# Moving start-up work from GpSimd and ScalarE to VectorE (weight remainders, one first-run product, the rounded down-projection weights) and delaying the last group's logits in the first expert block

A Trainium2 kernel in raw Bass, reviewed for correctness before it was run.

## The reference

~~~python
import numpy as np
import jax
import jax.numpy as jnp
def _softmax(x, axis=-1):
    return jax.nn.softmax(x, axis=axis)
def _gelu(x):
    return jax.nn.gelu(x, approximate=True)
def _silu(x):
    return jax.nn.silu(x)
def _sigmoid(x):
    return jax.nn.sigmoid(x)
def _layernorm(x, axis=-1, eps=1e-05):
    m = jnp.mean(x, axis=axis, keepdims=True)
    v = jnp.var(x, axis=axis, keepdims=True)
    return (x - m) / jnp.sqrt(v + eps)
def _scatter_add(tgt, idx, src, axis=0):
    return tgt.at[idx].add(src)
def _segment_sum(src, seg, n):
    return jax.ops.segment_sum(src, seg, n)
kernel_name = 'mk_sandwich_d1_jaxref_r8_87afa9'
def setup_inputs(seed: int=0):
    np.random.seed(seed)
    _w = jnp.asarray
    def _L0_attn_setup():
        import jax, jax.numpy as jnp
        import numpy as np
        from jax import lax
        D_MODEL = 128
        N_HEADS = 8
        D_HEAD = 64
        D_INNER = N_HEADS * D_HEAD
        B, T = (4, 512)
        LN_EPS = 1e-05
        NORM_EPS = 1e-12
        key = jax.random.key(seed)
        ks = jax.random.split(key, 6)
        s_proj = (2.0 / (D_MODEL + D_INNER)) ** 0.5
        x = jax.random.normal(ks[0], (B, T, D_MODEL), jnp.float32)
        Wq = jax.random.normal(ks[1], (D_MODEL, D_INNER), jnp.float32) * s_proj
        Wk = jax.random.normal(ks[2], (D_MODEL, D_INNER), jnp.float32) * s_proj
        Wv = jax.random.normal(ks[3], (D_MODEL, D_INNER), jnp.float32) * s_proj
        Wa = jax.random.normal(ks[4], (D_MODEL, D_INNER), jnp.float32) * s_proj
        ba = jnp.full((D_INNER,), 3.0, jnp.float32)
        Wo = jax.random.normal(ks[5], (D_INNER, D_MODEL), jnp.float32) * s_proj
        gamma = jnp.ones((D_MODEL,), jnp.float32)
        beta = jnp.zeros((D_MODEL,), jnp.float32)
        return {'x': x, 'Wq': Wq, 'Wk': Wk, 'Wv': Wv, 'Wa': Wa, 'ba': ba, 'Wo': Wo, 'gamma': gamma, 'beta': beta}
    _L0_attn_in = _L0_attn_setup()
    def _L0_ffn_setup():
        import jax, jax.numpy as jnp
        import numpy as np
        B, S, D = (1, 256, 128)
        E, K, F = (8, 2, 176)
        NS = 2
        SCALE = 2.5
        def _swiglu_mlp(x, wg, wu, wd):
            return jax.nn.silu(x @ wg) * (x @ wu) @ wd
        key = jax.random.key(seed)
        ks = jax.random.split(key, 8)
        s = 0.02
        return {'hidden_states': jax.random.normal(ks[0], (B, S, D), jnp.float32), 'gate_w': jax.random.normal(ks[1], (E, D), jnp.float32) * s, 'w_gate': jax.random.normal(ks[2], (E, D, F), jnp.float32) * s, 'w_up': jax.random.normal(ks[3], (E, D, F), jnp.float32) * s, 'w_down': jax.random.normal(ks[4], (E, F, D), jnp.float32) * s, 'sw_gate': jax.random.normal(ks[5], (D, F * NS), jnp.float32) * s, 'sw_up': jax.random.normal(ks[6], (D, F * NS), jnp.float32) * s, 'sw_down': jax.random.normal(ks[7], (F * NS, D), jnp.float32) * s}
    _L0_ffn_in = _L0_ffn_setup()
    _d = {'L0_attn_x': _L0_attn_in['x'], 'L0_attn_Wq': _L0_attn_in['Wq'], 'L0_attn_Wk': _L0_attn_in['Wk'], 'L0_attn_Wv': _L0_attn_in['Wv'], 'L0_attn_Wa': _L0_attn_in['Wa'], 'L0_attn_ba': _L0_attn_in['ba'], 'L0_attn_Wo': _L0_attn_in['Wo'], 'L0_attn_gamma': _L0_attn_in['gamma'], 'L0_attn_beta': _L0_attn_in['beta'], 'L0_ffn_gate_w': _L0_ffn_in['gate_w'], 'L0_ffn_w_gate': _L0_ffn_in['w_gate'], 'L0_ffn_w_up': _L0_ffn_in['w_up'], 'L0_ffn_w_down': _L0_ffn_in['w_down'], 'L0_ffn_sw_gate': _L0_ffn_in['sw_gate'], 'L0_ffn_sw_up': _L0_ffn_in['sw_up'], 'L0_ffn_sw_down': _L0_ffn_in['sw_down']}
    _x0 = _d['L0_attn_x']
    _d['L0_attn_x'] = jax.random.normal(jax.random.fold_in(jax.random.key(seed), 1), (8, 1024, 128), dtype=_x0.dtype)
    del _x0
    return _d
def reference(L0_attn_x, L0_attn_Wq, L0_attn_Wk, L0_attn_Wv, L0_attn_Wa, L0_attn_ba, L0_attn_Wo, L0_attn_gamma, L0_attn_beta, L0_ffn_gate_w, L0_ffn_w_gate, L0_ffn_w_up, L0_ffn_w_down, L0_ffn_sw_gate, L0_ffn_sw_up, L0_ffn_sw_down):
    def _L0_attn_ref(x, Wq, Wk, Wv, Wa, ba, Wo, gamma, beta):
        import jax, jax.numpy as jnp
        import numpy as np
        from jax import lax
        D_MODEL = 128
        N_HEADS = 8
        D_HEAD = 64
        D_INNER = N_HEADS * D_HEAD
        B, T = (4, 512)
        LN_EPS = 1e-05
        NORM_EPS = 1e-12
        Bx, Tx, _ = x.shape
        residual = x
        mu = jnp.mean(x, axis=-1, keepdims=True)
        var = jnp.var(x, axis=-1, keepdims=True)
        xn = (x - mu) / jnp.sqrt(var + LN_EPS) * gamma + beta
        def heads(y):
            return jnp.moveaxis(y.reshape(Bx, Tx, N_HEADS, D_HEAD), 1, 0)
        q = heads(xn @ Wq)
        k = heads(xn @ Wk)
        v = heads(xn @ Wv)
        alpha = jax.nn.sigmoid(heads(xn @ Wa + ba))
        knorm = jnp.linalg.norm(k, axis=-1, keepdims=True)
        k = k / jnp.maximum(knorm, NORM_EPS)
        def step(S, inp):
            q_t, k_t, v_t, a_t = inp
            S = a_t[..., None] * S + k_t[..., None] * v_t[..., None, :]
            o_t = jnp.einsum('bhji,bhj->bhi', S, q_t)
            return (S, o_t)
        S0 = jnp.zeros((Bx, N_HEADS, D_HEAD, D_HEAD), x.dtype)
        _, outs = lax.scan(step, S0, (q, k, v, alpha))
        out = jnp.moveaxis(outs, 0, 1).reshape(Bx, Tx, D_INNER) @ Wo
        return out + residual
    def _L0_ffn_ref(hidden_states, gate_w, w_gate, w_up, w_down, sw_gate, sw_up, sw_down):
        import jax, jax.numpy as jnp
        import numpy as np
        B, S, D = (1, 256, 128)
        E, K, F = (8, 2, 176)
        NS = 2
        SCALE = 2.5
        def _swiglu_mlp(x, wg, wu, wd):
            return jax.nn.silu(x @ wg) * (x @ wu) @ wd
        identity = hidden_states
        x = hidden_states.reshape(-1, hidden_states.shape[-1])
        T = x.shape[0]
        logits = x.astype(jnp.float32) @ gate_w.astype(jnp.float32).T
        scores = jax.nn.softmax(logits, axis=-1)
        topk_w, topk_i = jax.lax.top_k(scores, K)
        topk_w = topk_w / (topk_w.sum(-1, keepdims=True) + 1e-20) * SCALE
        combine = jnp.zeros((T, E), jnp.float32).at[jnp.arange(T)[:, None], topk_i].set(topk_w)
        g = jax.nn.silu(jnp.einsum('td,edf->etf', x, w_gate)) * jnp.einsum('td,edf->etf', x, w_up)
        expert_out = jnp.einsum('etf,efd->etd', g, w_down)
        y = jnp.einsum('te,etd->td', combine, expert_out).astype(x.dtype)
        y = y.reshape(identity.shape)
        return y + _swiglu_mlp(identity, sw_gate, sw_up, sw_down)
    x = L0_attn_x
    x = x + _layernorm(_L0_attn_ref(_layernorm(x, axis=-1), L0_attn_Wq, L0_attn_Wk, L0_attn_Wv, L0_attn_Wa, L0_attn_ba, L0_attn_Wo, L0_attn_gamma, L0_attn_beta), axis=-1)
    x = x + _layernorm(_L0_ffn_ref(_layernorm(x, axis=-1), L0_ffn_gate_w, L0_ffn_w_gate, L0_ffn_w_up, L0_ffn_w_down, L0_ffn_sw_gate, L0_ffn_sw_up, L0_ffn_sw_down), axis=-1)
    return x
_drawn_inputs = setup_inputs
def setup_inputs(seed=0):
    import zlib
    import numpy as np
    out = dict(_drawn_inputs(seed))
    spreads = {'L0_attn_ba': (3.0, 0.2), 'L0_attn_gamma': (1.0, 0.2), 'L0_attn_beta': (0.0, 0.1)}
    factors = {}
    for name, (base, spread) in spreads.items():
        noise = np.random.default_rng([zlib.crc32(name.encode()), seed]).standard_normal(out[name].shape)
        drawn = base * np.exp(spread * noise) if base else spread * noise
        out[name] = jnp.asarray(drawn.astype(out[name].dtype))
    for name, factor in factors.items():
        out[name] = (out[name] * factor).astype(out[name].dtype)
    return out
~~~

## The kernel before

This version passed the check below.

Parts that the change does not touch are left out, as marked.

~~~python
import concourse.bass as bass
from concourse import mybir
from contextlib import ExitStack
F32 = mybir.dt.float32
F32R = mybir.dt.float32r
U32 = mybir.dt.uint32
ALU = mybir.AluOpType
ACT = mybir.ActivationFunctionType
AX = mybir.AxisListType
B, SEQ, D = 8, 1024, 128
H, DH = 8, 64
P = 128
NT = 4
GT = NT * P
NG = B * SEQ // GT
NP_ = H // 2
SEQ_GROUPS = SEQ // GT
E, F, NS, TOPK, SCALE = 8, 176, 2, 2, 2.5
EF = E * F
FT = EF // P
SF = F * NS
FTILES = [(t, P) for t in range(FT)] + [(FT, P), (FT + 1, P), (FT + 2, SF - 2 * P)]
NF = len(FTILES)
LAG = 3
SPLIT = NF - 2
LN_EPS, NORM_EPS = 1e-5, 1e-12
LEVELS = [0, 1, 2, 4, 8, 16, 32, 64]
BLOCKS = LEVELS.index(16)
BANK = {l: 1 - l % 2 for l in range(1, len(LEVELS))}
T_AT = {2: 0, 4: 256, 8: 384, 16: 448, 32: 480, 64: 496, 128: 504}
# ... lines 31 to 108 left out
class Link:
    def __init__(self, engine, sem):
        self.engine, self.sem, self.n = engine, sem, 0
    def __call__(self, instruction):
        self.n += 1
        instruction.then_inc(self.sem, 1)
        self.engine.wait_ge(self.sem, self.n)
class Norms:
    def __init__(self, nc, s, st, mv, ve, rs, half):
# ... lines 118 to 140 left out
def build(nc, x, Wq, Wk, Wv, Wa, ba, Wo, gamma, beta, gate_w, w_gate, w_up, w_down, sw_gate, sw_up, sw_down,
# ... lines 142 to 145 left out
    with top:
        def sbuf(ctx, name, shape, dt=F32):
            return ctx.enter_context(nc.sbuf_tensor(name, shape, dt))
        def sem(name):
            return top.enter_context(nc.semaphore(name))
        def clear(engine, used):
            for s in used.all:
                engine.sem_clear(s)
        X = sbuf(top, "X", [P, NG * NT, D])
        LG = sbuf(top, "LG", [P, NG * NT, E])
        ident = sbuf(top, "ident", [P, P])
        ST = sbuf(top, "ST", [P, 2, NT, 6])
        MV = sbuf(top, "MV", [P, 2, NT, 2])
        VE = sbuf(top, "VE", [P, 2, NT])
        RS = sbuf(top, "RS", [P, 2, NT])
        HALF = sbuf(top, "HALF", [P, NT * H])
        XHAT = sbuf(top, "XHAT", [P, NT, D])
        XH2 = sbuf(top, "XH2", [P, NT, D])
        OSUM = sbuf(top, "OSUM", [P, NT, D])
        X1 = sbuf(top, "X1", [P, 2, NT, D])
        OT = sbuf(top, "OT", [P, NP_, GT])
        WO = sbuf(top, "WO", [P, NP_, D])
        XT2 = sbuf(top, "XT2", [P, GT])
        GW = sbuf(top, "GW", [P, E])
        GUH = sbuf(top, "GUH", [P, 2, EF + SF], F32R)
        GUR = sbuf(top, "GUR", [P, 2, EF + SF])
        WD = sbuf(top, "WD", [P, NF, D])
        RANK = sbuf(top, "RANK", [P, E])
        CHT = sbuf(top, "CHT", [P, NT, 2 * E])
        CH = sbuf(top, "CH", [P, NT, E], F32R)
        W8 = [sbuf(top, f"W8_{i}", [P, NT, E]) for i in range(4)]
        R1 = [sbuf(top, f"R1_{i}", [P, NT, 1]) for i in range(4)]
        LMAX = sbuf(top, "LMAX", [P, NG * NT, 1])
        XTMP = sbuf(top, "XTMP", [P, GT])
        XH = sbuf(top, "XH", [P, 2, GT], F32R)
        XL = sbuf(top, "XL", [P, 2, GT], F32R)
# ... lines 182 to 207 left out
        PARTS = 5
        def route(link, part, g, done):
# ... lines 210 to 235 left out
            else:
# ... lines 237 to 241 left out
                nc.vector.tensor_copy(CHT[:, :, 0:E], CH[:, :, :].bitcast(F32))
                nc.vector.tensor_tensor(CHT[:, :, E:], one, CH[:, :, :].bitcast(F32), ALU.subtract).then_inc(done, 1)
        def centre(link, tiles, done):
            link(nc.vector.tensor_reduce(LMAX[:, tiles, :], LG[:, tiles, :], AX.X, ALU.max))
            n = tiles.stop - tiles.start
            nc.vector.tensor_tensor(LG[:, tiles, :], LG[:, tiles, :], LMAX[:, tiles, :].broadcast_to([P, n, E]), ALU.subtract).then_inc(done, 1)
        BUT_LAST, LAST = slice(0, (NG - 1) * NT), slice((NG - 1) * NT, NG * NT)
        att = ExitStack()
        with att:
            WH = sbuf(att, "WH", [P, 4, H * DH], F32R)
            WL = sbuf(att, "WL", [P, 4, H * DH], F32R)
            BA = sbuf(att, "BA", [P, NP_])
            GB = sbuf(att, "GB", [P, 2])
            MASK = sbuf(att, "MASK", [P, 4, P], U32)
            X1N = sbuf(att, "X1N", [P, NT, D])
            Q0 = sbuf(att, "Q0", [P, 2, 2, GT])
            Q = sbuf(att, "Q", [P, NP_, 2, GT])
            K = sbuf(att, "K", [P, NP_, GT])
            KSQ = sbuf(att, "KSQ", [P, 2, GT])
            N2 = sbuf(att, "N2", [P, NT, H])
            RN = sbuf(att, "RN", [P, NT, H])
            AL = sbuf(att, "AL", [P, NP_, GT])
            TT = sbuf(att, "TT", [P, NP_, GT])
            V = sbuf(att, "V", [P, NT, H * DH])
            AT = sbuf(att, "AT", [P, 2, NT * 2, P])
            KTOK = sbuf(att, "KTOK", [P, 2, NT, P])
            S = sbuf(att, "S", [P, NP_, NT + 1, P])
            RAW = Q[:, :, 0, :]
            L = [att.enter_context(nc.psum_tensor(f"L{i}", [P, 2 * NT * P], F32)) for i in range(2)]
            PJ = [att.enter_context(nc.psum_tensor(f"PJ{i}", [P, GT], F32)) for i in range(2)]
            OB = [att.enter_context(nc.psum_tensor(f"OB{i}", [P, GT], F32)) for i in range(2)]
            def take_input(act, s, got, slot):
                nc.scalar.activation(XTMP[:, :], got, ACT.Identity, scale=GB[:, 0:1], bias=GB[:, 1:2]).then_inc(s.xn_tmp, 1)
                act.wait_ge(s.xn_tmp, 1)
                nc.scalar.activation(XH[:, slot, :], XTMP[:, :], ACT.Copy).then_inc(s.xh_ready, 1)
            def input_remainder(pool, s, slot):
                pool.wait_ge(s.xh_ready, 1)
                nc.gpsimd.tensor_tensor(XL[:, slot, :], XTMP[:, :], XH[:, slot, :].bitcast(F32), ALU.subtract).then_inc(s.xl_ready, 1)
            A = [AttentionSems(lambda name: sem(f"a{i}_{name}")) for i in range(2)]
            with nc.Block() as block:
                s = A[0]
                @block.sync
                def _(sp):
                    sp.dma_start(X[:, 0:NT, :], x_g[:, 0, :, :]).then_inc(load_first, 16)
                    for i, w in enumerate((Wq, Wk, Wv, Wa)):
                        sp.dma_start(RAW[:, i, :], w).then_inc(load_w, 16)
                    sp.dma_start(ident[:, :], c_ident).then_inc(load_c, 16)
                    with nc.allow_non_contiguous_dma(reason="small vectors put on partitions"):
# ... lines 290 to 299 left out
                    sp.dma_start(RANK[:, :], c_rank).then_inc(load_ffn, 16)
                    sp.dma_start(WD[:, 0:FT, :], w_down.rearrange("e f d -> (e f) d").rearrange("(t p) d -> p t d", p=P)).then_inc(load_ffn, 16)
                    sp.dma_start(WD[:, FT:FT + 2, :], sw_down[0:2 * P, :].rearrange("(t p) d -> p t d", p=P)).then_inc(load_ffn, 16)
                    sp.dma_start(WD[0:SF - 2 * P, FT + 2, :], sw_down[2 * P:SF, :]).then_inc(load_ffn, 16)
                    sp.wait_ge(load_c, 7 * 16)
                @block.gpsimd
                def _(pool):
                    nc.gpsimd.memset(HALF[:, :], -0.5).then_inc(s.q_one, 1)
                    nc.gpsimd.memset(Q0[:, :, :, :], 0.0)
                    pool.wait_ge(s.q_one, 1)
                    norm = norms(s)
                    norm.roots(pool, 1, [0])
                    norm.roots(pool, 2, [0])
                    pool.wait_ge(s.act_evac, 1)
                    nc.gpsimd.tensor_tensor(WL[:, :, :], RAW, WH[:, :, :].bitcast(F32), ALU.subtract).then_inc(s.q_up, 1)
                    input_remainder(pool, s, 0)
                @block.scalar
                def _(act):
                    act.wait_ge(load_w, 4 * 16)
                    nc.scalar.activation(WH[:, :, :], RAW, ACT.Copy).then_inc(s.act_evac, 1)
                    act.wait_ge(s.xt_done, 1)
                    take_input(act, s, OB[1][:, :], 0)
                @block.tensor
                def _(pe):
# ... lines 324 to 326 left out
                        last = nc.tensor.transpose(OB[1][:, t * P:(t + 1) * P], XHAT[:, t, :], ident[:, :])
                    last.then_inc(s.xt_done, 1)
                @block.vector
                def _(v):
                    link, norm = Link(v, s.link), norms(s)
                    v.wait_ge(load_first, 16)
                    x1 = lambda t: X1[:, 0, t, :]
                    link(norm(v, link, 1, lambda t: group_tile(0, t), x1))
                    norm(v, link, 2, x1, lambda t: XHAT[:, t, :]).then_inc(s.xhat_ready, 1)
            FIRST = [[], [("k", 2), ("q", 2), ("a", 2)], [("k", 3)], [("q", 3)], [("a", 3)], [("v", 0), ("v", 1)], [("v", 2), ("v", 3)], []]
            BETWEEN = [("r", 0), ("r", 1), ("t", 0)]
            SECOND = [[("x", 0)], [("l", 0)], [("k", 4)], [("q", 4)], [("a", 4)], [("k", 5), ("q", 5)], [("a", 5), ("n", 0)], [("n", 1)]]
            END = [("n", 2), ("n", 3), ("r", 2), ("r", 3)]
            NEXT = [it for it in sum(SECOND, []) + END if it[0] in "kqan"]
            NL = len(LEVELS)
            def attention_block(g, hf, start=False, first=False, final=False):
                s, other = A[hf], A[1 - hf]
                left_out = lambda it: first and it[0] in "xl" or final and (it in NEXT or it[0] == "t") or start and it not in NEXT
                items = [it for it in sum(FIRST, []) + BETWEEN + sum(SECOND, []) + END if not left_out(it)]
                at_item = {it: i for i, it in enumerate(items)}
                taken = [sum(1 for w, _ in items[:i + 1] if (w == "v") == (items[i][0] == "v")) for i in range(len(items))]
                taken_sem = lambda i: s.v_scaled if items[i][0] == "v" else s.act_evac
                evac = lambda *item: taken[at_item[item]]
                lv = lambda c, l, i: (c * NL + l) * 2 + i + 1
                up = lambda c, l, i: (c * (NL - 1) + l - 1) * 2 + i + 1
# ... lines 352 to 354 left out
                with nc.Block() as block:
# ... lines 356 to 359 left out
                    def _(pe):
                        def item(kind, n):
# ... lines 362 to 382 left out
                            elif kind == "l":
                                pe.wait_ge(s.act_evac, evac("x", 0))
                                for t in range(NT):
                                    last = nc.tensor.matmul(bank[:, t * E:(t + 1) * E], XT2[:, t * P:(t + 1) * P], GW[:, :],
# ... lines 387 to 392 left out
                        def level(c, l, i):
                            p, sz = 2 * c + i, LEVELS[l]
                            if l == 0:
                                if c:
                                    pe.wait_ge(s.act_evac, evac("q", p))
                                    pe.wait_ge(s.s_step, NT * (i + 1))
                            elif l == 1:
                                if c:
                                    pe.wait_ge(s.q_one, i + 1)
                                pe.wait_ge(s.merged, mg(c, 0, i))
                            else:
                                pe.wait_ge(s.q_up, uq(c, l - 1, i))
                                pe.wait_ge(s.k_up, up(c, l - 1, i))
                                if 2 < l < BLOCKS + 2:
# ... lines 407 to 445 left out
                        def key_values(c, i):
                            p = 2 * c + i
                            pe.wait_ge(s.act_evac, evac("r", p))
                            for t in range(NT):
                                last = nc.tensor.matmul(L[i][:, t * P:(t + 1) * P], KTOK[:, i, t, :],
# ... lines 451 to 498 left out
                    def _(act):
                        def item(kind, n):
# ... lines 501 to 511 left out
                            elif kind == "q":
                                if not start:
                                    act.wait_ge(s.lv_done, lv(n // 2 - 1, 0, n % 2))
                                    if n >= NP_:
                                        act.wait_ge(s.q_one, n - NP_ + 1)
                                for h in range(2):
                                    rows = slice(h * DH, (h + 1) * DH)
# ... lines 519 to 530 left out
                            else:
                                last = nc.scalar.activation(KTOK[:, n % 2, :, :].rearrange("p t k -> p (t k)"), bank[:, :], ACT.Copy)
                            last.then_inc(s.act_evac, 1)
                        def place(c, l):
                            sz = LEVELS[l]
# ... lines 536 to 543 left out
                        def take_outputs(c, i):
                            act.wait_ge(s.o_done, 2 * c + i + 1)
                            nc.scalar.activation(OT[:, 2 * c + i, :], OB[i][:, :], ACT.Copy).then_inc(s.ot_ready, 1)
                        def last_update(c, i):
                            p = 2 * c + i
# ... lines 549 to 557 left out
                        if not first:
                            nc.scalar.activation(OT[:, NP_ - 1, :], OB[1][:, :], ACT.Copy).then_inc(s.ot_last, 1)
                        for l in range(NL):
                            if l == 2 and not final:
# ... lines 562 to 574 left out
                        for l in range(NL):
# ... lines 576 to 582 left out
                            if l < 2:
                                take_outputs(0, l)
                                if final:
                                    act.wait_ge(load_ffn, 8 * 16)
                                    nc.scalar.activation(GUH[:, l, :], GUR[:, l, :], ACT.Copy)
                        for it in END[:-2]:
                            item(*it)
                        for i in range(2):
                            last_update(1, i)
                            item("r", 2 + i)
                        for i in range(2 if final else 1):
                            take_outputs(1, i)
                    @block.gpsimd
                    def _(pool):
                        def first_runs(p):
                            pool.wait_ge(s.act_evac, evac("a", p))
                            if p >= NP_ and not start:
                                pool.wait_ge(s.o_done, p - NP_ + 1)
                            nc.gpsimd.tensor_tensor(Q[:, p % NP_, :, :], Q0[:, p % 2, :, :],
                                                    AL[:, p % NP_, :].unsqueeze(1).broadcast_to([P, 2, GT]), ALU.mult).then_inc(s.q_one, 1)
                        def gate_products(c):
                            pair = slice(2 * c % NP_, 2 * c % NP_ + 2)
                            before = 7 if c == 2 and not start else 0
                            if before:
                                pool.wait_ge(s.s_step, 2 * NT)
                            for n, sz in enumerate((2, 4, 8, 16, 32, 64, 128)):
                                src = AL[:, pair, :] if sz == 2 else TT[:, pair, T_AT[sz // 2]:T_AT[sz // 2] + 2 * GT // sz]
                                src = src.rearrange("p n (m two) -> p n m two", two=2)
                                if n:
                                    pool.wait_ge(s.t_ready, before + n)
                                nc.gpsimd.tensor_tensor(TT[:, pair, T_AT[sz]:T_AT[sz] + GT // sz], src[:, :, :, 0],
                                                        src[:, :, :, 1], ALU.mult).then_inc(s.t_ready, 1)
                        def update(c, l, i):
                            p, sz = 2 * c + i, LEVELS[l]
                            pool.wait_ge(s.lv_done, lv(c, l, i))
                            if c and sz > 1:
                                pool.wait_ge(s.t_ready, l - 1)
                            q = Q[:, p, :, :].rearrange("p h (m two s) -> p h m two s", two=2, s=sz)[:, :, :, 1, :]
                            t = run_products(p, sz)[:, :, 0].unsqueeze(1).unsqueeze(3).broadcast_to([P, 2, GT // sz // 2, sz])
                            nc.gpsimd.tensor_tensor(q, q, t, ALU.mult).then_inc(s.q_up, 1)
                        def key_norms(t):
                            nc.gpsimd.tensor_tensor(RN[:, t, :], N2[:, t, :], HALF[:, 0:H], ALU.pow).then_inc(s.rn_ready, 1)
                        def prepare_next():
                            for p in (NP_, NP_ + 1):
                                first_runs(p)
                            gate_products(2)
                        if start:
                            prepare_next()
                            return
                        norm = norms(s)
                        key_norms(0)
                        norm.roots(pool, 1, [1])
                        for t in range(1, NT):
# ... lines 636 to 654 left out
                    def _(v):
                        link, norm = Link(v, s.link), norms(s)
                        def squared_norms():
                            for t in range(NT):
                                v.wait_ge(s.act_evac, evac("n", t))
                                nc.vector.tensor_reduce(N2[:, t, :], KSQ[:, t % 2, :].rearrange("p (h d) -> p h d", d=DH), AX.X, ALU.add).then_inc(s.sq_read, 1)
                            v.wait_ge(s.sq_read, NT)
                            nc.vector.tensor_scalar(N2[:, :, :], N2[:, :, :], NORM_EPS ** 2, None, ALU.max)
                        def scale_values(t):
# ... lines 664 to 666 left out
                            nc.vector.tensor_tensor(V[:, t, :].rearrange("p (h d) -> p h d", d=DH),
                                                    PJ[i % 2][:, :].rearrange("p (h d) -> p h d", d=DH),
                                                    RN[:, t, :].unsqueeze(2).broadcast_to([P, H, DH]), ALU.mult).then_inc(s.v_scaled, 1)
                        x2, xh2 = lambda t: group_tile(g - 1, t), lambda t: XH2[:, t, :]
                        attended = lambda t: OSUM[:, t, :]
# ... lines 672 to 693 left out
                        def levels(c):
                            for l, sz in enumerate(LEVELS):
                                for i in range(2):
                                    p = 2 * c + i
                                    v.wait_ge(s.lv_done, lv(c, l, i))
                                    if l:
# ... lines 700 to 702 left out
                                        t = run_products(p, sz)[:, :, 1].unsqueeze(2).broadcast_to([P, GT // sz // 2, sz])
                                        nc.vector.tensor_tensor(k, k, t, ALU.mult).then_inc(s.k_up, 1)
                                    if l == 0:
                                        if c:
                                            v.wait_ge(s.within_done, i + 1)
                                        nc.vector.tensor_tensor(AT[:, i, :, :], L[i][:, :].rearrange("p (n i) -> p n i", i=P),
                                                                ident[:, :].unsqueeze(1).broadcast_to([P, 2 * NT, P]), ALU.mult).then_inc(s.merged, 1)
                                    elif l < BLOCKS:
                                        m = P // sz // 2
# ... lines 712 to 718 left out
                                elif final and l == 2:
                                    v.wait_ge(s.act_evac, evac("l", 0))
                                    centre(link, BUT_LAST, s.exp_in)
                                elif final and l > 3:
# ... lines 723 to 726 left out
                        def states(c):
                            for i in range(2):
                                p = 2 * c + i
                                v.wait_ge(s.kv_done, p + 1)
                                for t in range(NT):
                                    kv = L[i][:, t * P:(t + 1) * P]
                                    if t:
                                        v.wait_ge(s.s_step, p * NT + t)
                                    if t == 0 and hf == 0:
                                        ins = nc.vector.tensor_copy(S[:, p, 1, :], kv)
                                    else:
                                        ins = nc.vector.scalar_tensor_tensor(S[:, p, t + 1, :], S[:, p, t, :],
                                                                             TT[:, p, T_AT[128] + t:T_AT[128] + t + 1], kv, ALU.mult, ALU.add)
                                    ins.then_inc(s.s_step, 1)
                        if start:
                            squared_norms()
                            return
                        if hf:
                            nc.vector.tensor_copy(S[:, :, 0, :], S[:, :, NT, :]).then_inc(s.carried, 1)
                            v.wait_ge(s.carried, 1)
                        if first:
                            v.wait_ge(load_rest, 16)
                        norm.statistics(link, 1, coming)
                        levels(0)
                        if not final:
                            norm.apply(v, 1, 2, x1, lambda t: XHAT[:, t, :]).then_inc(s.xhat_ready, 1)
                        states(0)
                        if not first:
                            norm.apply(v, 0, 3, x2, xh2).then_inc(s.xh2_ready, 1)
                        levels(1)
                        if not final:
                            squared_norms()
                        if final:
                            route(link, PARTS - 1, 0, s.routed)
                        states(1)
            def run_products(p, sz):
                src = AL[:, p, :] if sz == 1 else TT[:, p, T_AT[sz]:T_AT[sz] + GT // sz]
                return src.rearrange("p (m two) -> p m two", two=2)
            attention_block(-1, 1, start=True)
            attention_block(0, 0, first=True)
            with nc.Fori(0, NG // 2 - 1) as b:
                attention_block(b * 2 + 1, 1)
                attention_block(b * 2 + 2, 0)
            attention_block(NG - 1, 1, final=True)
        moe = ExitStack()
        with moe:
            GUL = sbuf(moe, "GUL", [P, 2, EF + SF], F32R)
            SELR = sbuf(moe, "SELR", [2 * E, FT, P])
            SEL = sbuf(moe, "SEL", [2 * E, FT, P], F32R)
            CT = sbuf(moe, "CT", [2 * E, 2, GT], F32R)
            SG = sbuf(moe, "SG", [P, 2, GT])
            TU = sbuf(moe, "TU", [P, 2, GT])
            HG = sbuf(moe, "HG", [P, LAG + 1, GT])
            HGH = sbuf(moe, "HGH", [P, LAG + 1, GT], F32R)
            HGL = sbuf(moe, "HGL", [P, LAG + 1, GT], F32R)
            WDH = sbuf(moe, "WDH", [P, SPLIT, D], F32R)
            WDL = sbuf(moe, "WDL", [P, SPLIT, D], F32R)
            YS = sbuf(moe, "YS", [P, GT])
            G = [moe.enter_context(nc.psum_tensor(f"G{i}", [P, GT], F32)) for i in range(2)]
            U = [moe.enter_context(nc.psum_tensor(f"U{i}", [P, GT], F32)) for i in range(2)]
            C = [moe.enter_context(nc.psum_tensor(f"C{i}", [P, GT], F32)) for i in range(2)]
            Y = [moe.enter_context(nc.psum_tensor(f"Y{i}", [P, GT], F32)) for i in range(2)]
            M = [MoeSems(lambda name: sem(f"m{i}_{name}")) for i in range(2)]
# ... lines 790 to 797 left out
            def take_next_act(act, s, slot):
                act.wait_ge(s.xt_done, 1)
                nc.scalar.activation(XH[:, slot, :], C[0][:, :], ACT.Copy).then_inc(s.xh_ready, 1)
                act.wait_ge(s.ct_done, 1)
                nc.scalar.activation(CT[:, slot, :], C[1][0:2 * E, :], ACT.Copy)
            def take_next_dve(v, s, slot):
                v.wait_ge(s.xh_ready, 1)
                nc.vector.tensor_tensor(XL[:, slot, :], C[0][:, :], XH[:, slot, :].bitcast(F32), ALU.subtract)
            with nc.Block() as block:
                s = M[0]
                @block.sync
                def _(sp):
                    sp.dma_start(SELR[:, :, :], c_sel).then_inc(load_sel, 16)
                @block.tensor
                def _(pe):
                    transpose_input().then_inc(s.xt_done, 1)
                    transpose_routing().then_inc(s.ct_done, 1)
                @block.scalar
                def _(act):
                    take_next_act(act, s, 0)
                    nc.scalar.activation(WDH[:, :, :], WD[:, 0:SPLIT, :], ACT.Copy)
                    act.wait_ge(load_sel, 16)
                    nc.scalar.activation(SEL[:, :, :], SELR[:, :, :], ACT.Copy)
                @block.gpsimd
                def _(pool):
                    nc.gpsimd.tensor_tensor(GUL[:, 0, :], GUR[:, 0, :], GUH[:, 0, :].bitcast(F32), ALU.subtract)
                @block.vector
                def _(v):
                    nc.vector.tensor_tensor(GUL[:, 1, :], GUR[:, 1, :], GUH[:, 1, :].bitcast(F32), ALU.subtract)
                    take_next_dve(v, s, 0)
            def store(sp, s, g):
                sp.wait_ge(s.x_final, 1)
                if isinstance(g, int):
                    sp.dma_start(y_g[:, g - 1, :, :], X[:, (g - 1) * NT:g * NT, :]).then_inc(stored, 16)
                else:
                    sp.dma_start(y_g[:, bass.ds(g - 1, 1), :, :].rearrange("p o t d -> p (o t) d"),
                                 X[:, bass.ds((g - 1) * NT, NT), :]).then_inc(stored, 16)
            def moe_block(g, hf, first=False, final=False):
                s, other = M[1 - hf], M[hf]
                spare = Y[1 - hf]
                with nc.Block() as block:
# ... lines 839 to 844 left out
                    def _(pe):
# ... lines 846 to 859 left out
                        def down(f):
                            rows = FTILES[f][1]
                            out = Y[hf][:, :]
                            if f >= SPLIT:
                                pe.wait_ge(s.hg_done, f + 1)
                                nc.tensor.matmul(out, WD[0:rows, f, :], HG[0:rows, f % (LAG + 1), :], start=False, stop=(f == NF - 1)).then_inc(s.down_done, 1)
                                return
                            pe.wait_ge(s.hgl_done, f + 1)
                            nc.tensor.matmul(out, WDL[:, f, :], HGH[:, f % (LAG + 1), :], start=(f == 0), stop=False)
                            nc.tensor.matmul(out, WDH[:, f, :], HGL[:, f % (LAG + 1), :], start=False, stop=False)
                            nc.tensor.matmul(out, WDH[:, f, :], HGH[:, f % (LAG + 1), :], start=False, stop=False).then_inc(s.down_done, 1)
                        for f in range(NF):
                            hidden(f)
                            if f == 1 and not first:
                                turn_output(pe, s, spare)
                            if f >= LAG:
                                down(f - LAG)
                            if f == FT + 1 and not final:
                                pe.wait_ge(s.hg_done, FT)
                                pe.wait_ge(s.xhat_ready, 1)
                                transpose_input().then_inc(s.xt_done, 1)
                            if f == NF - 1 and not final:
                                pe.wait_ge(s.routed, 1)
                                transpose_routing().then_inc(s.ct_done, 1)
                            if first and f == 1:
                                output_product(s, spare)
                            if first and f == 9:
                                pe.wait_ge(s.xh2_ready, 1)
                                for t in range(NT):
                                    last = nc.tensor.transpose(spare[:, t * P:(t + 1) * P], XH2[:, t, :], ident[:, :])
                                last.then_inc(s.xt2_done, 1)
                            if first and f == 10:
                                pe.wait_ge(s.xt2_ready, 1)
                                for t in range(NT):
                                    last = nc.tensor.matmul(spare[:, t * E:(t + 1) * E], XT2[:, t * P:(t + 1) * P], GW[:, :], start=True, stop=True)
                                last.then_inc(s.logits_done, 1)
                        for f in range(NF - LAG, NF):
                            down(f)
                    @block.scalar
                    def _(act):
                        if not first:
                            take_output(s, spare)
                        for f, (_, rows) in enumerate(FTILES):
                            act.wait_ge(s.g_done, f + 1)
                            if f >= 2:
                                act.wait_ge(s.tu_done, f - 1)
                            nc.scalar.activation(SG[0:rows, f % 2, :], G[f % 2][0:rows, :], ACT.Silu).then_inc(s.silu_done, 1)
                            if 1 <= f <= SPLIT:
                                act.wait_ge(s.hg_done, f)
                                if f > LAG + 1:
                                    act.wait_ge(s.down_done, f - LAG - 1)
                                nc.scalar.activation(HGH[:, (f - 1) % (LAG + 1), :], HG[:, (f - 1) % (LAG + 1), :], ACT.Copy).then_inc(s.hgh_done, 1)
                            if first and f == 9:
                                act.wait_ge(s.xt2_done, 1)
                                nc.scalar.activation(XT2[:, :], spare[:, :], ACT.Copy).then_inc(s.xt2_ready, 1)
                            if first and f == 10:
                                act.wait_ge(s.logits_done, 1)
                                nc.scalar.activation(LG[:, LAST, :], spare[:, 0:NT * E].rearrange("p (t e) -> p t e", e=E), ACT.Copy).then_inc(s.logits_ready, 1)
                            if f == FT + 1 and not final:
                                take_next_act(act, s, 1 - hf)
                        if first:
                            act.wait_ge(s.exp_in, 1)
                            nc.scalar.activation(LG[:, LAST, :], LG[:, LAST, :], ACT.Exp)
                    @block.gpsimd
                    def _(pool):
                        norm = norms(s)
                        if first:
                            nc.gpsimd.tensor_tensor(WDL[:, :, :], WD[:, 0:SPLIT, :], WDH[:, :, :].bitcast(F32), ALU.subtract)
                        for f in range(SPLIT):
                            pool.wait_ge(s.hgh_done, f + 1)
                            if f > LAG:
                                pool.wait_ge(s.down_done, f - LAG)
                            nc.gpsimd.tensor_tensor(HGL[:, f % (LAG + 1), :], HG[:, f % (LAG + 1), :], HGH[:, f % (LAG + 1), :].bitcast(F32), ALU.subtract).then_inc(s.hgl_done, 1)
                            if first:
                                if f == 0:
# ... lines 935 to 947 left out
                    def _(v):
                        link, norm = Link(v, s.link), norms(s)
                        def unit(f):
# ... lines 951 to 955 left out
                            if f >= FT:
# ... lines 957 to 960 left out
                                return
                            nc.vector.tensor_tensor(TU[:, f % 2, :], SG[:, f % 2, :], U[f % 2][:, :], ALU.mult).then_inc(s.tu_done, 1)
                            v.wait_ge(s.tu_done, f + 1)
                            nc.vector.tensor_tensor(HG[:, f % (LAG + 1), :], TU[:, f % 2, :], C[f % 2][:, :], ALU.mult).then_inc(s.hg_done, 1)
                        coming, attended = lambda t: group_tile(g + 1, t), lambda t: OSUM[:, t, :]
                        made = lambda t: spare[:, t * P:(t + 1) * P]
                        for f in range(NF):
# ... lines 968 to 983 left out
                            else:
                                if f == 2:
                                    add_residual(v, s, spare, (NG - 1) % 2)
                                    norm.statistics(link, 0, attended)
                                elif f == 4:
                                    norm.apply(v, 0, 2, attended, attended).then_inc(s.normed, 1)
                                elif f == 6:
                                    v.wait_ge(s.x_final, 1)
                                    norm.statistics(link, 0, lambda t: group_tile(NG - 1, t))
                                elif f == 8:
                                    norm.apply(v, 0, 3, lambda t: group_tile(NG - 1, t), lambda t: XH2[:, t, :]).then_inc(s.xh2_ready, 1)
                                elif f == FT:
                                    v.wait_ge(s.logits_ready, 1)
                                    centre(link, LAST, s.exp_in)
            def take_output(s, bank):
                nc.scalar.activation(YS[:, :], bank[:, :], ACT.Copy).then_inc(s.y_out, 1)
            def turn_output(pe, s, bank):
                pe.wait_ge(s.y_out, 1)
                for t in range(NT):
                    last = nc.tensor.transpose(bank[:, t * P:(t + 1) * P], YS[:, t * P:(t + 1) * P], ident[:, :])
                last.then_inc(s.y_turned, 1)
            def add_normed(pool, s, g):
                pool.wait_ge(s.normed, 1)
                x = group_of(X, g - 1)
                nc.gpsimd.tensor_tensor(x, x, OSUM[:, :, :], ALU.add).then_inc(s.x_final, 1)
            moe_block(0, 0, first=True)
            with nc.Fori(0, NG // 2 - 1) as b:
# ... lines 1011 to 1034 left out
_INS = ["L0_attn_x", "L0_attn_Wq", "L0_attn_Wk", "L0_attn_Wv", "L0_attn_Wa", "L0_attn_ba", "L0_attn_Wo", "L0_attn_gamma",
# ... lines 1036 to 1050 left out
def kernel(**inputs):
# ... lines 1052 to 1058 left out
    for name, a in {**given, **{f"const_{n}": a for n, a in constants().items()}}.items():
        arrays[name] = a
        args.append(nc.dram_tensor(name, a.shape, _mybir.dt.from_np(a.dtype), kind="ExternalInput").ap())
    out = nc.dram_tensor("out_0", (B, SEQ, D), F32, kind="ExternalOutput").ap()
# ... lines 1063 to 1066 left out
~~~

## The change

The change shortens the kernel's serial start by sharing its set-up work with VectorE. The remainder `WL` is split between GpSimd and VectorE, the second pair's first-run product in the start block moves to VectorE through a shared helper `one_run`, and `WDH` is rounded on VectorE instead of ScalarE. In the first expert block, the last group's logit transpose and product move to f = 10 and 11 and the centring to f = 12, so that PE, ScalarE and VectorE wait less for one another.

~~~diff
--- before.py
+++ after.py
@@ -310,9 +310,9 @@
                     norm = norms(s)
                     norm.roots(pool, 1, [0])
                     norm.roots(pool, 2, [0])
                     pool.wait_ge(s.act_evac, 1)
-                    nc.gpsimd.tensor_tensor(WL[:, :, :], RAW, WH[:, :, :].bitcast(F32), ALU.subtract).then_inc(s.q_up, 1)
+                    nc.gpsimd.tensor_tensor(WL[:, 0:2, :], RAW[:, 0:2, :], WH[:, 0:2, :].bitcast(F32), ALU.subtract)
                     input_remainder(pool, s, 0)
                 @block.scalar
                 def _(act):
                     act.wait_ge(load_w, 4 * 16)
@@ -332,8 +332,10 @@
                     v.wait_ge(load_first, 16)
                     x1 = lambda t: X1[:, 0, t, :]
                     link(norm(v, link, 1, lambda t: group_tile(0, t), x1))
                     norm(v, link, 2, x1, lambda t: XHAT[:, t, :]).then_inc(s.xhat_ready, 1)
+                    v.wait_ge(s.act_evac, 1)
+                    nc.vector.tensor_tensor(WL[:, 2:4, :], RAW[:, 2:4, :], WH[:, 2:4, :].bitcast(F32), ALU.subtract)
             FIRST = [[], [("k", 2), ("q", 2), ("a", 2)], [("k", 3)], [("q", 3)], [("a", 3)], [("v", 0), ("v", 1)], [("v", 2), ("v", 3)], []]
             BETWEEN = [("r", 0), ("r", 1), ("t", 0)]
             SECOND = [[("x", 0)], [("l", 0)], [("k", 4)], [("q", 4)], [("a", 4)], [("k", 5), ("q", 5)], [("a", 5), ("n", 0)], [("n", 1)]]
             END = [("n", 2), ("n", 3), ("r", 2), ("r", 3)]
@@ -597,10 +599,9 @@
                         def first_runs(p):
                             pool.wait_ge(s.act_evac, evac("a", p))
                             if p >= NP_ and not start:
                                 pool.wait_ge(s.o_done, p - NP_ + 1)
-                            nc.gpsimd.tensor_tensor(Q[:, p % NP_, :, :], Q0[:, p % 2, :, :],
-                                                    AL[:, p % NP_, :].unsqueeze(1).broadcast_to([P, 2, GT]), ALU.mult).then_inc(s.q_one, 1)
+                            one_run(nc.gpsimd, p).then_inc(s.q_one, 1)
                         def gate_products(c):
                             pair = slice(2 * c % NP_, 2 * c % NP_ + 2)
                             before = 7 if c == 2 and not start else 0
                             if before:
@@ -622,9 +623,9 @@
                             nc.gpsimd.tensor_tensor(q, q, t, ALU.mult).then_inc(s.q_up, 1)
                         def key_norms(t):
                             nc.gpsimd.tensor_tensor(RN[:, t, :], N2[:, t, :], HALF[:, 0:H], ALU.pow).then_inc(s.rn_ready, 1)
                         def prepare_next():
-                            for p in (NP_, NP_ + 1):
+                            for p in (NP_,) if start else (NP_, NP_ + 1):
                                 first_runs(p)
                             gate_products(2)
                         if start:
                             prepare_next()
@@ -738,8 +739,10 @@
                                         ins = nc.vector.scalar_tensor_tensor(S[:, p, t + 1, :], S[:, p, t, :],
                                                                              TT[:, p, T_AT[128] + t:T_AT[128] + t + 1], kv, ALU.mult, ALU.add)
                                     ins.then_inc(s.s_step, 1)
                         if start:
+                            v.wait_ge(s.act_evac, evac("a", NP_ + 1))
+                            one_run(nc.vector, NP_ + 1)
                             squared_norms()
                             return
                         if hf:
                             nc.vector.tensor_copy(S[:, :, 0, :], S[:, :, NT, :]).then_inc(s.carried, 1)
@@ -758,8 +761,11 @@
                             squared_norms()
                         if final:
                             route(link, PARTS - 1, 0, s.routed)
                         states(1)
+            def one_run(engine, p):
+                return engine.tensor_tensor(Q[:, p % NP_, :, :], Q0[:, p % 2, :, :],
+                                            AL[:, p % NP_, :].unsqueeze(1).broadcast_to([P, 2, GT]), ALU.mult)
             def run_products(p, sz):
                 src = AL[:, p, :] if sz == 1 else TT[:, p, T_AT[sz]:T_AT[sz] + GT // sz]
                 return src.rearrange("p (m two) -> p m two", two=2)
             attention_block(-1, 1, start=True)
@@ -814,9 +820,8 @@
                     transpose_routing().then_inc(s.ct_done, 1)
                 @block.scalar
                 def _(act):
                     take_next_act(act, s, 0)
-                    nc.scalar.activation(WDH[:, :, :], WD[:, 0:SPLIT, :], ACT.Copy)
                     act.wait_ge(load_sel, 16)
                     nc.scalar.activation(SEL[:, :, :], SELR[:, :, :], ACT.Copy)
                 @block.gpsimd
                 def _(pool):
@@ -824,8 +829,9 @@
                 @block.vector
                 def _(v):
                     nc.vector.tensor_tensor(GUL[:, 1, :], GUR[:, 1, :], GUH[:, 1, :].bitcast(F32), ALU.subtract)
                     take_next_dve(v, s, 0)
+                    nc.vector.tensor_copy(WDH[:, :, :], WD[:, 0:SPLIT, :])
             def store(sp, s, g):
                 sp.wait_ge(s.x_final, 1)
                 if isinstance(g, int):
                     sp.dma_start(y_g[:, g - 1, :, :], X[:, (g - 1) * NT:g * NT, :]).then_inc(stored, 16)
@@ -882,14 +888,14 @@
                                 pe.wait_ge(s.routed, 1)
                                 transpose_routing().then_inc(s.ct_done, 1)
                             if first and f == 1:
                                 output_product(s, spare)
-                            if first and f == 9:
+                            if first and f == FT - 1:
                                 pe.wait_ge(s.xh2_ready, 1)
                                 for t in range(NT):
                                     last = nc.tensor.transpose(spare[:, t * P:(t + 1) * P], XH2[:, t, :], ident[:, :])
                                 last.then_inc(s.xt2_done, 1)
-                            if first and f == 10:
+                            if first and f == FT:
                                 pe.wait_ge(s.xt2_ready, 1)
                                 for t in range(NT):
                                     last = nc.tensor.matmul(spare[:, t * E:(t + 1) * E], XT2[:, t * P:(t + 1) * P], GW[:, :], start=True, stop=True)
                                 last.then_inc(s.logits_done, 1)
@@ -908,12 +914,12 @@
                                 act.wait_ge(s.hg_done, f)
                                 if f > LAG + 1:
                                     act.wait_ge(s.down_done, f - LAG - 1)
                                 nc.scalar.activation(HGH[:, (f - 1) % (LAG + 1), :], HG[:, (f - 1) % (LAG + 1), :], ACT.Copy).then_inc(s.hgh_done, 1)
-                            if first and f == 9:
+                            if first and f == FT - 1:
                                 act.wait_ge(s.xt2_done, 1)
                                 nc.scalar.activation(XT2[:, :], spare[:, :], ACT.Copy).then_inc(s.xt2_ready, 1)
-                            if first and f == 10:
+                            if first and f == FT:
                                 act.wait_ge(s.logits_done, 1)
                                 nc.scalar.activation(LG[:, LAST, :], spare[:, 0:NT * E].rearrange("p (t e) -> p t e", e=E), ACT.Copy).then_inc(s.logits_ready, 1)
                             if f == FT + 1 and not final:
                                 take_next_act(act, s, 1 - hf)
@@ -991,9 +997,9 @@
                                     v.wait_ge(s.x_final, 1)
                                     norm.statistics(link, 0, lambda t: group_tile(NG - 1, t))
                                 elif f == 8:
                                     norm.apply(v, 0, 3, lambda t: group_tile(NG - 1, t), lambda t: XH2[:, t, :]).then_inc(s.xh2_ready, 1)
-                                elif f == FT:
+                                elif f == FT + 1:
                                     v.wait_ge(s.logits_ready, 1)
                                     centre(link, LAST, s.exp_in)
             def take_output(s, bank):
                 nc.scalar.activation(YS[:, :], bank[:, :], ACT.Copy).then_inc(s.y_out, 1)
~~~

## The check

The check is the build for the chip, then a run in the instruction-level simulator with its race detector on. The run must end, and the outputs must be finite and agree with the reference within bounds. The ways it can end:

A. it passes
B. a data race: two accesses to the same memory (SBUF, PSUM or DRAM) that nothing orders, a PSUM bank conflict among them
C. a semaphore race: a wait that different increments can meet, or an increment or clear that is not ordered with a wait and can change what the wait sees
D. deadlock or hang: instructions wait on each other for ever, whether the build finds the cycle, the simulator stops, or the run times out
E. NaN or inf turns up in an output or on the way
F. wrong values: finite, but they differ from the reference by more than the check allows
G. a read of memory that was never written or still holds another tile's data, or an access out of bounds
H. the build refuses the kernel: no space, an operand or instruction that the hardware rules do not allow, or a check of the builder such as low-precision accumulation
I. the chip stops the program with an error

## The review, before the run

**Least trusted place: `gate_products(2)` in the start block.**

With `start=True` the items are k4, q4, a4, k5, q5, a5, n0 to n3. All of them count on `s.act_evac`, so `evac("a", 4)` is 3 and `evac("a", 5)` is 6.

Before the change, GpSimd ran `first_runs(4)` and `first_runs(5)` and then `gate_products(2)`. The second call's `pool.wait_ge(s.act_evac, evac("a", p))` therefore held GpSimd until count 6. Now `for p in (NP_,) if start else (NP_, NP_ + 1)` runs only p = 4, and GpSimd has waited only for count 3.

`gate_products(2)` takes `pair = slice(0, 2)`. For sz = 2 it reads `AL[:, pair, :]`, that is `AL[:, 0]` and `AL[:, 1]`. ScalarE's item a5 writes `AL[:, 1]` and brings the count to 6.

Nothing in `gate_products` replaces the lost wait:
- `before` is 0 because `start` is true.
- `if n:` skips the wait at n = 0.
- The later waits are on `t_ready`, which GpSimd itself raises.
- The new `v.wait_ge(s.act_evac, evac("a", NP_ + 1))` holds VectorE only, and `one_run(nc.vector, NP_ + 1)` signals nobody.

GpSimd's read and ScalarE's write of `AL[:, 1, :]` are therefore unordered. Both lie in one block, so no block boundary separates them.

The timing does not help either. By the Trainium skill's GPSIMD page, a two-input op costs about 2.6 cycles per element, so the 1024-element first run takes about 2.2 µs. ScalarE must meanwhile finish k5, q5 (a loop over two halves) and a5, each over 512 columns at 0.83 ns plus overhead, which is also about 2 µs or more. Either access may come first. If GpSimd is first, it reads never-written bytes; either way the pair is unordered.

**`one_run` on VectorE.** It reads `Q0[:, 1]` (q5, counted before a5) and `AL[:, 1]` after count 6, and writes `Q[:, 1]`. GpSimd writes `Q[:, 0]`, so the outputs are disjoint. `s.q_one` falls from 2 increments to 1 in this block. The `q` item's wait is under `if not start`, and level 1's wait sits in a level that the start block does not run. `squared_norms` follows and needs n0, which comes after a5, so there is no cycle.

**Initial block.**
- VectorE waits for `act_evac` 1, which ScalarE raises after `load_w` 64, so `RAW` and `WH` are both ready.
- Slices 0:2 and 2:4 of `WL` cover it without overlap, and its readers are in later blocks.
- The removed `q_up` increment has no visible waiter here. Some sync and PE lines are hidden, so a small doubt remains.
- `RAW` aliases `Q`, but `Q` is next written one block later.

**`WDH` on VectorE.** `WD` was loaded before the final attention block's `act.wait_ge(load_ffn, 8 * 16)`, and VectorE already reads `GUR` in this block on the same footing. SPLIT = 12 slices are all fully loaded. `WDL` reads `WDH` one block later. VectorE already writes F32R in `XL` and `GUL`, so the output dtype is not new. Inputs start at partition 0.

**Logits at f = 10, 11, 12.**
- `xh2_ready` comes from VectorE at f = 8; PE consumes it at 10.
- Logits are made and copied at 11, and VectorE waits for `logits_ready` at 12.
- ScalarE's copy precedes its f = 12 `take_next_act`, so VectorE's wait is not behind a wait that VectorE must satisfy.
- `exp_in` is waited for after ScalarE's loop. Each semaphore still has one increment, and `spare` stays apart from `Y[hf]`.

**Build.** `one_run` is defined before `attention_block` is first called. The conditional tuple in the `for` parses as intended, and shapes are unchanged.

Chances: A 5%, B 85%, C 1%, D 2%, E 3%, F 1%, G 2%, H 1%, I 0%.

Forecast: B

## The result

The version failed with a data race.

~~~text
RaceCondition: Single-core race (core 0)
WRITE(AL) without proper synchronization with prior op READ(AL) which is Pool instruction #13, but this WRITE is only synchronized with Pool instructions through #11.
Prior Instruction I-265 :  PL TensorTensor out=[dt.float32@TT_set:[[2048, 128], [512, 2], [1, 256]]] in=[dt.float32@AL_set:[[2048, 128], [2, 512]], dt.float32@AL_set+1:[[2048, 128], [2, 512]]] op=AluOpType.mult  update:S[a1_t_ready]++1
Current Instruction I-250 : ACT Activation wait:S[a1_proj_done]>=6 out=[dt.float32@AL_set+512:[[2048, 128], [1, 512]]] in=[dt.float32@PJ1_set:[[512, 128], [1, 512]], dt.float32@BA_set+1:[[4, 128], [1, 1]], 1, 0] func=ActivationFunctionType.Sigmoid  update:S[a1_act_evac]++1
~~~

## The repair

A later version passed the same check. Against the failing version:

~~~diff
--- before.py
+++ after.py
@@ -598,18 +598,19 @@
                     def _(pool):
                         def first_runs(p):
                             pool.wait_ge(s.act_evac, evac("a", p))
                             if p >= NP_ and not start:
                                 pool.wait_ge(s.o_done, p - NP_ + 1)
                             one_run(nc.gpsimd, p).then_inc(s.q_one, 1)
                         def gate_products(c):
                             pair = slice(2 * c % NP_, 2 * c % NP_ + 2)
                             before = 7 if c == 2 and not start else 0
+                            pool.wait_ge(s.act_evac, evac("a", 2 * c + 1))
                             if before:
                                 pool.wait_ge(s.s_step, 2 * NT)
                             for n, sz in enumerate((2, 4, 8, 16, 32, 64, 128)):
                                 src = AL[:, pair, :] if sz == 2 else TT[:, pair, T_AT[sz // 2]:T_AT[sz // 2] + 2 * GT // sz]
                                 src = src.rearrange("p n (m two) -> p n m two", two=2)
                                 if n:
                                     pool.wait_ge(s.t_ready, before + n)
                                 nc.gpsimd.tensor_tensor(TT[:, pair, T_AT[sz]:T_AT[sz] + GT // sz], src[:, :, :, 0],
                                                         src[:, :, :, 1], ALU.mult).then_inc(s.t_ready, 1)
~~~

## Why

**The fault.** The change dropped one call that did two jobs. In the start block, GpSimd used to run `first_runs(4)` and `first_runs(5)` and then `gate_products(2)`. The second call computed a product, and through `pool.wait_ge(s.act_evac, evac("a", p))` it also held GpSimd until the gates of p = 5 were in `AL`.

The new line `for p in (NP_,) if start else (NP_, NP_ + 1):` keeps only p = 4 at the start. The moved product took its wait to VectorE, as `v.wait_ge(s.act_evac, evac("a", NP_ + 1))`. That holds VectorE only.

**The counts.** With `start=True` the items are k4, q4, a4, k5, q5, a5, then n0 to n3. None is a `v` item, so all count on `s.act_evac`: `evac("a", 4)` is 3 and `evac("a", 5)` is 6. After the change GpSimd has waited for 3 when it enters `gate_products(2)`.

There `pair` is `slice(0, 2)`. The pass for sz = 2 reads `AL[:, pair, :]`, which is both `AL[:, 0]` and `AL[:, 1]`. Nothing else orders that read: `before` is 0, `if n:` skips the `t_ready` wait on the first pass, and the later `t_ready` counts are raised by GpSimd itself.

**The message.** The prior instruction is a `PL TensorTensor` with `AluOpType.mult`. Its inputs are `AL_set` and `AL_set+1`, each with pattern `[2, 512]`. These are the even and odd elements of 1024 gates, hence both rows of the pair. It updates `a1_t_ready` and reads `AL` rather than `TT`, so it is the sz = 2 product.

The current instruction is a ScalarE `Sigmoid` that writes 512 elements at `AL_set+512`, which is `AL[:, 1, :]`. Its wait `S[a1_proj_done]>=6` matches the sixth item, a5. The detector met the read first and then a write that carries no ordering with it.

**The repair.** It adds one line, `pool.wait_ge(s.act_evac, evac("a", 2 * c + 1))`, at the head of `gate_products`. For c = 2 this waits for `evac("a", 5)`, which is 6 in the start block. That count is raised by the very instruction that writes `AL[:, 1]`, and a4's count of 3 lies below it. The read now follows both writes, so this is a cure and does more than silence the check.

In later blocks `prepare_next` still calls `first_runs(5)`, which waits for the same value, so there the new wait adds nothing for c = 2. What it adds for c = 1 depends on GpSimd lines that are left out.

**What is not at fault.** The repair leaves the `WL` split, the `WDH` move, the later logits and `one_run` on VectorE as they were, and the repaired version passed. Within this check those parts are sound.

**What is not settled.** The run stopped at the race, so it does not show what values `TT` would have held or how far the outputs would have been off.

## On a chip

It could do harm on a chip: the engines run in parallel and, as the Trainium skill's "Trainium Architecture — The Big Picture" states, unsynchronised access to the same memory is a real hazard. If GpSimd reads `AL[:, 1]` before ScalarE's sigmoid lands, the second pair's gate products in `TT` for the first group are built from old bytes. How often the timing would bring this about on silicon is not run.

## The review in hindsight

The review was right, in letter and in place. The deciding step was to ask what else the removed `first_runs(5)` had guaranteed: it noted that the call "held GpSimd until count 6", then compared that with the 3 still waited for and with `AL[:, pair, :]`, which spans both rows. It closed the escapes one by one: `before` is 0, `if n:` skips the first wait, `t_ready` is raised by GpSimd itself, and VectorE's new wait "signals nobody".

The timing estimate left open which access comes first. The tool met the read first, but the verdict did not rest on that. No real flaw shows: the other moves it judged safe are unchanged in the version that passed.

## What to carry to other kernels

When an instruction moves to another engine and takes its semaphore wait with it, later instructions on the old engine may have relied on that wait without stating it. List what the old engine reads and writes after the removed wait, and check that each of these accesses is still ordered against the other engines' accesses to the same memory; for a read, look for a wait on that engine covering the count of its producer. Where a helper reads a whole range of rows, let it wait for all of their writers itself, so that this ordering does not hang on a wait in its callers. In the repaired `gate_products` one count covers both rows, because both are written by ScalarE and counted in order on `act_evac`; writers on several engines or semaphores must each be covered.
